# Packed rounds of the GNN kernel: type and loop counts at fixed PSUM columns, with the tile offsets folded into the relative node numbers

A Trainium2 kernel in raw Bass, reviewed for correctness before it was run.

## The reference

~~~python
import numpy as np
import jax
import jax.numpy as jnp
def _softmax(x, axis=-1):
    return jax.nn.softmax(x, axis=axis)
def _gelu(x):
    return jax.nn.gelu(x, approximate=True)
def _silu(x):
    return jax.nn.silu(x)
def _sigmoid(x):
    return jax.nn.sigmoid(x)
def _layernorm(x, axis=-1, eps=1e-05):
    m = jnp.mean(x, axis=axis, keepdims=True)
    v = jnp.var(x, axis=axis, keepdims=True)
    return (x - m) / jnp.sqrt(v + eps)
def _scatter_add(tgt, idx, src, axis=0):
    return tgt.at[idx].add(src)
def _segment_sum(src, seg, n):
    return jax.ops.segment_sum(src, seg, n)
kernel_name = 'mk_gnn_resnorm_d1_gnn_r8_119b18'
def setup_inputs(seed: int=0):
    np.random.seed(seed)
    _w = jnp.asarray
    def _rec_inputs():
        import jax
        import jax.numpy as jnp
        _gk = jax.random.key(seed)
        x = -0.0003713 + 1 * jax.random.normal(jax.random.fold_in(_gk, 1), (12500, 128), jnp.float32)
        _s = jax.random.randint(jax.random.fold_in(_gk, 2), (100000,), 0, 12500, jnp.int32)
        _d = jax.random.randint(jax.random.fold_in(_gk, 3), (100000,), 0, 12500, jnp.int32)
        _loop = jnp.arange(12500, dtype=jnp.int32)
        src = jnp.concatenate([_s, _d, _loop])
        dst = jnp.concatenate([_d, _s, _loop])
        _o = jnp.argsort(dst, stable=True)
        src = src[_o]
        dst = dst[_o]
        edge_type_8 = jax.random.randint(jax.random.fold_in(_gk, 12), (212500,), 0, 8, jnp.int32)
        return (x, src, dst, edge_type_8)
    x, src, dst, edge_type_8 = _rec_inputs()
    def _L0_gnn_setup():
        import jax, jax.numpy as jnp
        import numpy as np
        N_NODES = 12500
        N_EDGES = 75000
        HID = 128
        N_ETYPES = 8
        key = jax.random.key(seed)
        ks = jax.random.split(key, 10)
        s = 1.0 / np.sqrt(HID)
        return {'h': jax.random.normal(ks[0], (N_NODES, HID), dtype=jnp.float32), 'edge_index': jax.random.randint(ks[1], (2, N_EDGES), 0, N_NODES, dtype=jnp.int64), 'edge_type': jax.random.randint(ks[2], (N_EDGES,), 0, N_ETYPES, dtype=jnp.int64), 'message_W': jax.random.uniform(ks[3], (N_ETYPES, HID, HID), jnp.float32, -s, s), 'message_b': jax.random.uniform(ks[4], (N_ETYPES, HID), jnp.float32, -s, s), 'gru_w_ih': jax.random.uniform(ks[5], (3 * HID, HID), jnp.float32, -s, s), 'gru_w_hh': jax.random.uniform(ks[6], (3 * HID, HID), jnp.float32, -s, s), 'gru_b_ih': jax.random.uniform(ks[7], (3 * HID,), jnp.float32, -s, s), 'gru_b_hh': jax.random.uniform(ks[8], (3 * HID,), jnp.float32, -s, s)}
    _L0_gnn_all = _L0_gnn_setup()
    _L0_gnn_in = {k: v for k, v in _L0_gnn_all.items() if k in ('message_W', 'message_b', 'gru_w_ih', 'gru_w_hh', 'gru_b_ih', 'gru_b_hh')}
    del _L0_gnn_all
    return {'x': x, 'src': src, 'dst': dst, 'edge_type_8': edge_type_8, 'L0_gnn_message_W': _L0_gnn_in['message_W'], 'L0_gnn_message_b': _L0_gnn_in['message_b'], 'L0_gnn_gru_w_ih': _L0_gnn_in['gru_w_ih'], 'L0_gnn_gru_w_hh': _L0_gnn_in['gru_w_hh'], 'L0_gnn_gru_b_ih': _L0_gnn_in['gru_b_ih'], 'L0_gnn_gru_b_hh': _L0_gnn_in['gru_b_hh']}
def reference(x, src, dst, edge_type_8, L0_gnn_message_W, L0_gnn_message_b, L0_gnn_gru_w_ih, L0_gnn_gru_w_hh, L0_gnn_gru_b_ih, L0_gnn_gru_b_hh):
    import jax
    import jax.numpy as jnp
    def _L0_gnn_ref(h, edge_index, edge_type, message_W, message_b, gru_w_ih, gru_w_hh, gru_b_ih, gru_b_hh):
        import jax, jax.numpy as jnp
        import numpy as np
        N_NODES = 12500
        N_EDGES = 75000
        HID = 128
        N_ETYPES = 8
        num_nodes = h.shape[0]
        src, dst = (edge_index[0], edge_index[1])
        all_msgs = jnp.einsum('nh,thd->ntd', h, message_W) + message_b
        msg = all_msgs[src, edge_type]
        messages = jax.ops.segment_sum(msg, dst, num_segments=num_nodes)
        gi = messages @ gru_w_ih.T + gru_b_ih
        gh = h @ gru_w_hh.T + gru_b_hh
        i_r, i_z, i_n = jnp.split(gi, 3, axis=-1)
        h_r, h_z, h_n = jnp.split(gh, 3, axis=-1)
        r = jax.nn.sigmoid(i_r + h_r)
        z = jax.nn.sigmoid(i_z + h_z)
        n = jnp.tanh(i_n + r * h_n)
        return (1.0 - z) * n + z * h
    edge_index = jnp.stack([src, dst])
    x = _layernorm(x + _L0_gnn_ref(x, edge_index, edge_type_8, L0_gnn_message_W, L0_gnn_message_b, L0_gnn_gru_w_ih, L0_gnn_gru_w_hh, L0_gnn_gru_b_ih, L0_gnn_gru_b_hh), axis=-1)
    return x
_drawn_inputs = setup_inputs
def setup_inputs(seed=0):
    import zlib
    import numpy as np
    out = dict(_drawn_inputs(seed))
    spreads = {}
    factors = {'L0_gnn_gru_b_ih': 4.308, 'L0_gnn_gru_b_hh': 5.666}
    for name, (base, spread) in spreads.items():
        noise = np.random.default_rng([zlib.crc32(name.encode()), seed]).standard_normal(out[name].shape)
        drawn = base * np.exp(spread * noise) if base else spread * noise
        out[name] = jnp.asarray(drawn.astype(out[name].dtype))
    for name, factor in factors.items():
        out[name] = (out[name] * factor).astype(out[name].dtype)
    return out
~~~

## The kernel before

This version passed the check below.

Parts that the change does not touch are left out, as marked.

~~~python
from contextlib import ExitStack
import concourse.bass as bass
from concourse import mybir
P = 128
F32 = mybir.dt.float32
BF16 = mybir.dt.bfloat16
I32 = mybir.dt.int32
ALU = mybir.AluOpType
ACT = mybir.ActivationFunctionType
AX = mybir.AxisListType.X
EPS = 1e-5
NEWTON = 3
def gnn_kernel(nc, x, src, dst, etype, w_msg, b_msg, w_ih, w_hh, b_ih, b_hh, out):
    ds = bass.ds
    NODES, HID = x.shape
    EDGES = src.shape[0]
    TYPES = w_msg.shape[0]
    NODE_TILES = -(-NODES // P)
    NODE_LAST = NODES - (NODE_TILES - 1) * P
    GATE = 3 * HID
    SPAN = 16
    CODES = SPAN * TYPES
    WINDOW = 64
    LAG = 2
    EARLY = 11
    EARLY_GROUPS = (6, 6, 5)
    EARLY_START = (0, 6, 12)
    EARLY_ROUND = 17
    EARLY_TILES = EARLY * EARLY_ROUND
    EARLY_EDGES = EARLY_TILES * P
    ROW_TILES = 12
    ROW_EDGES = 1625
    ROW_SLOTS = ROW_TILES * P
    ROWS = -(-(EDGES - EARLY_EDGES) // ROW_EDGES)
    ROW_REST = EDGES - EARLY_EDGES - (ROWS - 1) * ROW_EDGES
    PACKED_TILES = ROWS * ROW_TILES
    GROUPS = (6, 5, 5)
    START = (0, 6, 11)
    ROUND = 16
    LAST_TILES = -(-ROW_REST // P)
    USED_TILES = (ROWS - 1) * ROW_TILES + LAST_TILES
    ROUNDS = EARLY + USED_TILES // ROUND
    PACKED_COLS = (ROUNDS - EARLY + 1) * ROUND
    TILES = EARLY_TILES + PACKED_COLS
    LAST = ROUNDS - 1
    COLUMN = EARLY_TILES - EARLY * ROUND
    SPARE_TILE = USED_TILES - 1
    SPARE_COL = EARLY_TILES + SPARE_TILE
    SPARE_SLOT = ROUND
    LAST_WINDOW_TILE = SPARE_TILE - GROUPS[2]
    LAST_ROW, LAST_ROW_SLOT = divmod(LAST_WINDOW_TILE, ROW_TILES)
    assert PACKED_TILES <= PACKED_COLS and SPARE_TILE == (ROUNDS - EARLY) * ROUND and LAST == NODE_TILES - 1 and HID == P
    assert GROUPS[1] < EARLY_GROUPS[1] and SPARE_SLOT < EARLY_ROUND and ROWS == LAST_ROW + 2 and LAST_ROW_SLOT * P >= 512
    LAST_BOUND = -1000.0 * (NODES + LAST_ROW) + LAST * P
    SAMPLE = 16
    REACH = (P + SPAN + SAMPLE) // SAMPLE
    GROUP_REACH = ((EARLY_GROUPS[0] - 1) * P + WINDOW - SPAN + SAMPLE) // SAMPLE
    SAMPLES = ROW_EDGES // SAMPLE + 1
    PART = ROW_EDGES + 2
    WIDE = (SAMPLES - 1 + GROUP_REACH) * SAMPLE + 1
    OVER = WIDE - ROW_EDGES
    LOOPS_MAX = 127
    STAGES = 7
    SRC_BITS, TYPE_BITS, NEXT_BITS = 14, 3, 4
    SHIFT = SRC_BITS + TYPE_BITS + NEXT_BITS
    assert NODES <= 1 << SRC_BITS and LOOPS_MAX < 1 << STAGES and OVER <= ROW_EDGES
    PIECE = ROW_EDGES // 6
    LOOSE = 96
    BLOCKS = -(-EDGES // (P * P))
    EDGE_TILES = -(-EDGES // P)
    FULL = EDGES // P - (BLOCKS - 1) * P
    REST = EDGES % P
    PAD_ROW = NODES + P
    ACC_ROWS = (NODE_TILES + 1) * P
    assert PAD_ROW < ACC_ROWS and NODES + WINDOW <= ACC_ROWS
    LOTS = (0, 36 * P, 57 * P, 78 * P, ACC_ROWS)
    N_MESSAGES_ZERO = 4
    PARTS = 3
    APPLIED = 3 * WINDOW
    TURNED = APPLIED + HID
    acc = nc.dram_tensor("message_rows", (ACC_ROWS, HID), F32, kind="Internal").ap()
    ctx = ExitStack()
    with ctx:
        def sb(name, shape, dt=F32):
            return ctx.enter_context(nc.sbuf_tensor(name, shape, dt))
        def pb(name):
            return ctx.enter_context(nc.psum_tensor(name, [P, 512], F32))
        def sem(name):
            return ctx.enter_context(nc.semaphore(name))
# ... lines 90 to 127 left out
        N_BAD = 20
# ... lines 129 to 153 left out
        bias_part = [sb(f"bias_part{n}", [1, 512], BF16) for n in range(PARTS)]
        bias_parts = sb("bias_parts", [P, 512], BF16)
        rows012 = sb("rows012", [P, P], BF16)
        zeros_f = sb("zeros_f", [P, 512])
        idx = sb("idx", [P, ROUND], I32)
        rows = sb("rows", [P, EARLY_ROUND, HID])
        rows_second = kinds_T[:, EARLY_TILES:TILES, :].rearrange("p t a -> p (t a)")[:, 0:EARLY_ROUND * HID].rearrange(
            "p (k d) -> p k d", d=HID)
        b_wide = rows_second[:, 0:TYPES, :].rearrange("p t d -> p (t d)")
        node_mask = [sb(f"node_mask{c}", [P, n, SPAN], BF16) for c, n in enumerate(EARLY_GROUPS)]
        type_mask = [sb(f"type_mask{c}", [P, n, P], BF16) for c, n in enumerate(EARLY_GROUPS)]
        onehot = [sb(f"onehot{c}", [P, n, CODES]) for c, n in enumerate(EARLY_GROUPS)]
        counts = sb("counts", [P, 3, WINDOW])
        messages_T = sb("messages_T", [P, ACC_ROWS])
        loops = sb("loops", [2 * TYPES, P], BF16)
        END_COLS = WINDOW + HID
        last_sums = messages_T[:, 0:TYPES * END_COLS].rearrange("p (t n) -> p t n", t=TYPES)
        last_x_turned = messages_T[:, TYPES * END_COLS:TYPES * END_COLS + P]
        last_x_tile = messages_T[:, TYPES * END_COLS + P:TYPES * END_COLS + P + HID]
        last_messages = messages_T[:, LAST * P:(LAST + 1) * P]
        assert TYPES * END_COLS + P + HID <= (EARLY + 4) * P
        def sets(name, cols, dt=F32):
            return [sb(f"{name}{s}", [P, cols], dt) for s in range(2)]
        x_next = sb("x_next", [P, HID])
# ... lines 178 to 196 left out
        G_COLS = BLOCKS * P
# ... lines 198 to 255 left out
        carried = sem("carried")
        rel_words_ready = sem("rel_words_ready")
        fields_ready = sem("fields_ready")
        fields_turned = sem("fields_turned")
        fields_copied = sem("fields_copied")
        tiles_first_ready = sem("tiles_first_ready")
        tiles_first_in = sem("tiles_first_in")
        packed_code_ready = sem("packed_code_ready")
        packed_offset_ready = sem("packed_offset_ready")
        loops_zero = sem("loops_zero")
        spread_ready = sem("spread_ready")
        gathered = [sem(f"gathered{k}") for k in range(EARLY_ROUND)]
        gathered_second = [sem(f"gathered_second{k}") for k in range(EARLY_ROUND)]
        idx_ready = [sem(f"idx_ready{c}") for c in range(3)]
        masks_ready = [sem(f"masks_ready{c}") for c in range(3)]
        onehot_ready = [sem(f"onehot_ready{c}") for c in range(3)]
        tiles_done = [sem(f"tiles_done{c}") for c in range(3)]
        sums_read = [sem(f"sums_read{c}") for c in range(3)]
        sums_copied = [sem(f"sums_copied{c}") for c in range(3)]
        counted = sem("counted")
# ... lines 276 to 330 left out
        N_FILLED = 3
        ROOT_STEPS = 3 + 2 * NEWTON
        PACK = ("rise", "differ", "first", "keep", "wrong", "worst", "shift", "next", "kinds", "low", "word",
                *(f"{name}{b}" for b in range(STAGES) for name in ("moves", "moved")),
                "src", "type", "next_kind", "shifts", "rel")
        AT = {name: 6 * (n + 1) for n, name in enumerate(PACK)}
        N_CONSTS = 7
        N_ZEROED = 9
        DST_DMAS, ROW_DMAS, N_WEIGHTS = 7, 4, 7
        N_TURNED = 4
        FIELDS = 4
        CHUNKS = ROW_TILES // 4
        FIELD_STEPS = {(EARLY - 3 + n // 6, n // 2 % 3): (n, n + 1) for n in range(0, 12, 2)}
        G_TURNS = [(a, b0, min(4, BLOCKS - b0)) for a in range(3) for b0 in range(0, BLOCKS, 4)]
        def load_flag(engine):
            engine.wait_ge(fits_ready, 1)
            return nc.values_load(fits[0:1, 0:1], engines=[engine.engine], min_val=0, max_val=1,
                                  skip_runtime_bounds_check_because="it is a product of comparisons")
        def early(r):
            return isinstance(r, int) and r < EARLY
        def groups(r):
            if early(r):
                return tuple((c, EARLY_GROUPS[c], EARLY_START[c]) for c in range(3))
            return tuple((c, GROUPS[c], START[c]) for c in range(3))
        def column(r, start):
            return r * EARLY_ROUND + start if early(r) else r * ROUND + (COLUMN + start)
        def packed(r, start):
            return r * ROUND + (start - EARLY * ROUND)
        def since(r, first):
            return not isinstance(r, int) or r >= first
        def of(j):
            return int(isinstance(j, int) and j == NODE_TILES - 1)
        def each_round(engine, body, packed_body):
            for r in range(EARLY + 1):
                body(r)
            with engine.Fori(EARLY + 1, LAST) as r:
                packed_body(r)
        def each_node_tile(engine, body):
            body(0)
            with engine.Fori(1, NODE_TILES) as j:
# ... lines 371 to 380 left out
        def rz_done(j):
            alone = NODE_TILES - 2
            return j + 1 + alone if isinstance(j, int) and j >= alone else (j + 1) * 2
        def wait_used(engine, semaphore, count):
            if not (isinstance(count, int) and count == 0):
                engine.wait_ge(semaphore, count)
        @block.sync
        def _(sp):
            def rows_of(values, a, b):
                return values[EARLY_EDGES + a * ROW_EDGES:EARLY_EDGES + b * ROW_EDGES].rearrange("(r c) -> r c", c=ROW_EDGES)
            def line(values, a, b):
                return values[a:b].rearrange("(p c) -> p c", p=1)
            def load_early(tile, values, block, done):
                n = min(P, EARLY_TILES - block * P)
                sp.dma_start(tile[0:n, block, :],
                             values[block * P * P:(block * P + n) * P].rearrange("(p e) -> p e", e=P)).then_inc(done, 16)
            whole, rest = ROWS - 1, EDGES - ROW_REST
            def load_rows(tile, values, done):
                sp.dma_start(tile[LOOSE:whole, 0:ROW_EDGES], rows_of(values, LOOSE, whole)).then_inc(done, 16)
                with nc.allow_non_contiguous_dma(reason="the edge that follows each row, once"):
# ... lines 401 to 581 left out
        def _(act):
# ... lines 583 to 586 left out
            act.wait_ge(src_turned, 1)
            copy(src_T[:, 0:EARLY_ROUND], turn[:, 0:EARLY_ROUND]).then_inc(src_ready, 1)
            copy(src_T[:, EARLY_ROUND:P], turn[:, EARLY_ROUND:P]).then_inc(src_ready, 1)
            with nc.allow_non_contiguous_dma(reason="the first dst of every early edge tile, once"):
                act.dma_start(first_early[0:1, :],
# ... lines 592 to 600 left out
            act.wait_ge(turned, 1)
            copy(rel_T[:, 0:EARLY_TILES], agg[1][:, 0:EARLY_TILES]).then_inc(turned_copied, 1)
            act.wait_ge(turned, 2)
            copy(kinds_T[:, 0:EARLY_TILES, 0], agg[2][:, 0:EARLY_TILES]).then_inc(turned_copied, 1)
# ... lines 605 to 609 left out
            for a in range(1, len(LOTS) - 1):
                n = (LOTS[a + 1] - LOTS[a]) // P
                copy(messages_T[:, LOTS[a]:LOTS[a + 1]].rearrange("p (n w) -> p n w", w=P),
                     zeros_f[:, 0:P].unsqueeze(1).broadcast_to([P, n, P])).then_inc(messages_zero, 1)
            act.wait_ge(turned, 3)
            copy(w_ih_T[:, :], gates[:, 0:GATE]).then_inc(turned_copied, 1)
            act.wait_ge(turned, 4)
            copy(w_hh_T[:, :], msg[:, 0:GATE]).then_inc(turned_copied, 1)
            def zero_sums(c):
                return copy(agg[c][:, :], zeros_f[:, :])
            def zero_counts():
                return copy(cnt[:, 0:3 * WINDOW], zeros_f[:, 0:3 * WINDOW])
            def next_indices(r, c, n, start):
                copy(idx[:, start:start + n], src_T[:, ds(column(r, start), n)]).then_inc(idx_ready[c], 1)
            def copy_sums(r, c):
                act.wait_ge(tiles_done[c], r + 1)
# ... lines 626 to 629 left out
                if isinstance(r, int) and r == LAST:
                    read.then_inc(sums_copied[c], 1)
                else:
                    read.then_inc(sums_read[c], 1)
                    act.wait_ge(sums_read[c], r + 1)
                    zero_sums(c).then_inc(sums_copied[c], 1)
            def copy_counts(r):
                act.wait_ge(counted, r + 1)
                wait_used(act, applied, r)
                if since(r, EARLY):
                    act.wait_ge(loops_added, r - (EARLY - 1))
                copy(counts[:, :, :], cnt[:, 0:3 * WINDOW].rearrange("p (c n) -> p c n", c=3)).then_inc(counts_read, 1)
                if since(r, 1):
                    copy_turned(r - 1)
                act.wait_ge(counts_read, r + 1)
                zero_counts().then_inc(counts_copied, 1)
            def copy_x_T(j):
                act.wait_ge(x_turned_ready, j + 1)
                wait_used(act, gates_ready, j)
                copy(x_T[:, :], x_turned[:, :]).then_inc(x_T_ready, 1)
            def copy_turned(j):
                if since(j, 1):
                    act.wait_ge(x_T_ready, j)
                if since(j, EARLY):
                    act.wait_ge(loop_x_ready[1], j - (EARLY - 1))
                copy(x_turned[:, :], xt).then_inc(x_turned_ready, 1)
            def copy_loops(r):
                act.wait_ge(loops_added, r - (EARLY - 2))
                if since(r, EARLY + 1):
                    act.wait_ge(spread_done[1], r - EARLY)
                copy(loops[:, :], loops_T[:, ds((r - 1) * P, P)]).then_inc(loops_ready, 1)
            def copy_messages(j, nodes_added):
                act.wait_ge(*nodes_added)
                wait_used(act, gates_ready, j)
                copy(messages[:, :], messages_T[:, ds(j * P, P)]).then_inc(messages_ready, 1)
            def finish_rz(j):
                s = of(j)
# ... lines 667 to 684 left out
            def copy_field(n):
                field, chunk = divmod(n, CHUNKS)
                END = EARLY_TILES + PACKED_TILES
# ... lines 688 to 690 left out
                copy(to.rearrange("p (r k) -> p k r", k=ROW_TILES)[:, 4 * chunk:4 * chunk + 4, :],
                     turn[:, 0:4 * ROWS].rearrange("p (k r) -> p k r", k=4)).then_inc(fields_copied, 1)
            def round_(r):
                if since(r, LAG + 1):
# ... lines 695 to 776 left out
        def _(dve):
# ... lines 778 to 828 left out
            for (i, a, b), (_, _, wide) in zip(pieces(ROW_EDGES), pieces(ROW_EDGES + 1)):
# ... lines 830 to 841 left out
                nc.vector.scalar_tensor_tensor(out=wrong, in0=moves_f[:, a + 1:b + 1], scalar=-1.0, in1=keep_f[:, a:b],
                                               op0=ALU.mult, op1=ALU.not_equal).then_inc(packing, 1)
                dve.wait_ge(packing, base + 4)
                nc.vector.tensor_reduce(extremes[0:ROWS, i:i + 1], wrong, AX, ALU.max).then_inc(packing, 1)
# ... lines 846 to 886 left out
                                    (12, 19, 0.0, ALU.is_lt), (19, N_BAD, LAST_BOUND, ALU.is_lt)):
                last = nc.vector.tensor_scalar(bad[:, a:b], extremes[:, a:b], limit, None, op)
            last.then_inc(bad_ready, 1)
            nc.vector.tensor_copy(iota_f[:, :], iota_i[:, :])
            step(nc.vector.tensor_copy(spare_f[:, :], spare_i[:, :]))
            nc.vector.tensor_copy(codes[:, 0:CODES], iota_f[:, :]).then_inc(codes_ready, 1)
            step(nc.vector.tensor_scalar(own_row[:, :], spare_f[:, :], float(-NODES), None, ALU.add))
            nc.vector.tensor_scalar(
                spread[:, :, :], iota_f[0:2 * TYPES, TYPES:2 * TYPES].unsqueeze(2).broadcast_to([2 * TYPES, TYPES, P]),
                own_row[0:2 * TYPES, 0:1], None, ALU.is_equal).then_inc(spread_ready, 1)
            dve.wait_ge(bad_summed, 1)
            step(nc.vector.tensor_reduce(bad_sum[0:1, 0:1], cnt[0:1, 0:N_BAD], AX, ALU.add))
            nc.vector.tensor_scalar(fits[0:1, 0:1], bad_sum[0:1, 0:1], 0.5, None, ALU.is_lt).then_inc(fits_ready, 1)
            def split_bias():
                done = [0]
                def bias_step(ins):
                    done[0] += 1
                    ins.then_inc(bias_steps, 1)
                    dve.wait_ge(bias_steps, done[0])
# ... lines 906 to 908 left out
                bias_step(nc.vector.tensor_copy(gate_bias[0:1, 3 * HID:4 * HID], bh_row[0:1, 2 * HID:GATE]))
                bias_step(nc.vector.tensor_copy(bias_part[0][0:1, :], gate_bias[0:1, :]))
                bias_step(nc.vector.tensor_tensor(bias_rest[0:1, :], gate_bias[0:1, :], bias_part[0][0:1, :], ALU.subtract))
                bias_step(nc.vector.tensor_copy(bias_part[1][0:1, :], bias_rest[0:1, :]))
                nc.vector.tensor_tensor(bias_part[2][0:1, :], bias_rest[0:1, :], bias_part[1][0:1, :],
                                        ALU.subtract).then_inc(bias_split, 1)
            def small_masks(r):
                wait_used(dve, counted, r)
                for c, n, start in groups(r):
                    cols = ds(column(r, start), n)
                    nc.vector.tensor_tensor(
                        node_mask[c][:, 0:n, :], rel_T[:, cols].unsqueeze(2).broadcast_to([P, n, SPAN]),
                        codes[:, 0:SPAN].unsqueeze(1).broadcast_to([P, n, SPAN]), ALU.is_equal)
                    nc.vector.tensor_tensor(
                        type_mask[c][:, 0:n, 0:2 * TYPES].rearrange("p n (a t) -> p n a t", t=TYPES),
                        kinds_T[:, cols, :].unsqueeze(3).broadcast_to([P, n, 2, TYPES]),
                        codes[:, 0:TYPES].unsqueeze(1).unsqueeze(1).broadcast_to([P, n, 2, TYPES]),
                        ALU.is_equal).then_inc(masks_ready[c], 1)
            def make_onehot(r, c):
                n, start = (EARLY_GROUPS[c], EARLY_START[c]) if early(r) else (GROUPS[c], START[c])
                wait_used(dve, tiles_done[c], r)
                nc.vector.tensor_tensor(
                    onehot[c][:, 0:n, :], code_T[:, ds(column(r, start), n)].unsqueeze(2).broadcast_to([P, n, CODES]),
                    codes[:, 0:CODES].unsqueeze(1).broadcast_to([P, n, CODES]),
                    ALU.is_equal).then_inc(onehot_ready[c], 1)
            def first_nodes(r):
                firsts = first_early if early(r) else first_packed
# ... lines 936 to 939 left out
            def add_messages(r, bank):
# ... lines 941 to 948 left out
                ins.then_inc(added, 1)
            def add_loops(r, nodes=None):
                nodes = nodes or first_nodes(r)
                dve.wait_ge(counts_copied, r + 1)
                for c, node in enumerate(nodes):
                    ins = nc.vector.tensor_tensor(loops_T[:, ds(node, WINDOW)], loops_T[:, ds(node, WINDOW)],
# ... lines 955 to 959 left out
            def loop_x(j, h):
# ... lines 961 to 969 left out
                nc.vector.tensor_tensor(
                    to[:, 4 * h:4 * h + 4, :], bank[:, :].rearrange("p (t n) -> p t n", t=4),
                    values.unsqueeze(1).broadcast_to([P, 4, P]), ALU.mult).then_inc(loop_x_ready[h], 1)
            def make_messages(j, due):
                dve.wait_ge(added, due)
# ... lines 975 to 1085 left out
            def take_nodes():
# ... lines 1087 to 1089 left out
                nc.vector.tensor_scalar(row_tiles_first[0:ROWS, :], shift_words[:, 0:ROW_SLOTS:P], row_first[0:ROWS, 0:1], None,
                                        ALU.add).then_inc(tiles_first_ready, 1)
                step(nc.vector.tensor_scalar(row_void[0:ROWS, :], iota_f[0:ROWS, 0:P], row_over[0:ROWS, 0:1], 1000.0,
                                             ALU.is_ge, ALU.mult))
                dve.wait_ge(packing, AT["rel"])
                over = rel_words[:, ROW_SLOTS - P:ROW_SLOTS]
                nc.vector.tensor_tensor(over, over, row_void[0:ROWS, :], ALU.add).then_inc(rel_words_ready, 1)
            def number_packed():
                dve.wait_ge(fields_copied, FIELDS * CHUNKS)
# ... lines 1099 to 1104 left out
                first = first_packed[0:1, 0:SPARE_TILE].rearrange("p (i k) -> p i k", k=ROUND)
                off = offset_packed[0:1, 0:SPARE_TILE].rearrange("p (i k) -> p i k", k=ROUND)
                for a, n in zip(START, GROUPS):
                    nc.vector.tensor_tensor(off[:, :, a:a + n], first[:, :, a:a + n],
                                            first[:, :, a:a + 1].broadcast_to([1, ROUNDS - EARLY, n]),
                                            ALU.subtract).then_inc(packed_offset_ready, 1)
                nc.vector.tensor_tensor(offset_packed[0:1, SPARE_TILE:SPARE_TILE + 1], first_packed[0:1, SPARE_TILE:SPARE_TILE + 1],
                                        first_packed[0:1, LAST_WINDOW_TILE:LAST_WINDOW_TILE + 1],
                                        ALU.subtract).then_inc(packed_offset_ready, 1)
                dve.wait_ge(packed_code_ready, 1)
            def mark_last_tile():
                cols, k = slice(SPARE_COL, SPARE_COL + 1), GROUPS[1]
                dve.wait_ge(counted, EARLY)
                nc.vector.tensor_tensor(
                    node_mask[1][:, k:k + 1, :], rel_T[:, cols].unsqueeze(2).broadcast_to([P, 1, SPAN]),
                    codes[:, 0:SPAN].unsqueeze(1).broadcast_to([P, 1, SPAN]), ALU.is_equal).then_inc(last_tile_ready, 1)
                nc.vector.tensor_tensor(
                    type_mask[1][:, k:k + 1, 0:2 * TYPES].rearrange("p n (a t) -> p n a t", t=TYPES),
                    kinds_T[:, cols, :].unsqueeze(3).broadcast_to([P, 1, 2, TYPES]),
                    codes[:, 0:TYPES].unsqueeze(1).unsqueeze(1).broadcast_to([P, 1, 2, TYPES]),
                    ALU.is_equal).then_inc(last_tile_ready, 1)
                dve.wait_ge(tiles_done[1], EARLY)
                nc.vector.tensor_tensor(
                    onehot[1][:, k:k + 1, :], code_T[:, cols].unsqueeze(2).broadcast_to([P, 1, CODES]),
                    codes[:, 0:CODES].unsqueeze(1).broadcast_to([P, 1, CODES]), ALU.is_equal).then_inc(last_tile_ready, 1)
            def prepare(r):
                if r == 1:
# ... lines 1132 to 1146 left out
            def round_(r):
                make_onehot(r, 1)
                make_onehot(r, 2)
                if since(r, LAG + 1):
                    finish_pre(r - LAG - 1)
                    finish_out(r - LAG - 1)
                if since(r, 1):
                    add_messages(r - 1, msg)
                if isinstance(r, int) and r == EARLY - 1:
                    dve.wait_ge(fields_turned, FIELDS * CHUNKS)
                    nc.vector.tensor_scalar(
                        loops_T[:, :].rearrange("p (n w) -> p n w", w=P),
                        codes[0:2 * TYPES, 0:P].unsqueeze(1).broadcast_to([2 * TYPES, ACC_ROWS // P, P]), 0.0, None,
                        ALU.mult).then_inc(loops_zero, 1)
                    dve.wait_ge(loops_zero, 1)
                if since(r, EARLY - 1):
                    add_loops(r)
                if since(r, EARLY + 1):
                    make_messages(r - LAG, r)
                if since(r, EARLY):
                    loop_x(r - 1, 0)
                    loop_x(r - 1, 1)
                if isinstance(r, int) and r == 1:
                    split_bias()
# ... lines 1171 to 1187 left out
            def last_round():
# ... lines 1189 to 1204 left out
                def add_window(c, bank, a, done):
                    into = messages_T[:, ds(nodes[c], WINDOW)]
                    nc.vector.tensor_tensor(into, into, bank[:, a:a + WINDOW], ALU.add).then_inc(done, 1)
                    dve.wait_ge(done, r + 1)
                dve.wait_ge(applied, r + 1)
# ... lines 1210 to 1235 left out
            with dve.Else():
# ... lines 1237 to 1247 left out
                STEPS = 6 + TYPES
# ... lines 1249 to 1283 left out
        def _(pe):
            extra = EARLY_TILES - P
            pe.wait_ge(consts, N_CONSTS)
            pe.wait_ge(src_f_ready, 1)
            nc.tensor.transpose(turn[:, 0:P], src_f[:, 0, :], ident[:, :]).then_inc(src_turned, 1)
            def turn_early(bank, values, done):
                nc.tensor.transpose(bank[:, 0:P], values[:, 0, :], ident[:, :])
                nc.tensor.transpose(bank[:, P:EARLY_TILES], values[0:extra, 1, :], ident[0:extra, 0:extra]).then_inc(done, 1)
            pe.wait_ge(src_f_ready, 2)
            nc.tensor.transpose(agg[0][:, 0:extra], src_f[0:extra, 1, :], ident[0:extra, 0:extra]).then_inc(src_turned, 1)
# ... lines 1294 to 1297 left out
            pe.wait_ge(bad_ready, 1)
            nc.tensor.matmul(cnt[:, 0:N_BAD], ones[:, :], bad[:, :], start=True, stop=True).then_inc(bad_summed, 1)
            pe.wait_ge(weights_in, N_WEIGHTS * 16)
            for bank, w in ((gates, w_ih_rows), (msg, w_hh_rows)):
                for a in range(3):
                    last = nc.tensor.transpose(bank[:, a * P:(a + 1) * P], w[:, a, :], ident[:, :])
                last.then_inc(turned, 1)
            pe.wait_ge(turned_copied, N_TURNED)
            pe.wait_ge(zeroed, N_ZEROED)
            pe.wait_ge(offset_ready, 1)
            def offsets(r):
                if isinstance(r, int) and r == EARLY:
                    pe.wait_ge(packed_offset_ready, 4)
                offs = []
                for c, n, start in groups(r):
                    values = offset_early if early(r) else offset_packed
                    a = column(r, start) if early(r) else packed(r, start)
                    _, group = nc.values_load_multi_w_load_instructions(
                        values[0:1, ds(a, n)], engines=[pe.engine], min_val=0, max_val=WINDOW - SPAN,
                        skip_runtime_bounds_check_because="checked on the chip before this path is taken")
                    offs.append(group)
                if isinstance(r, int) and r == LAST:
                    _, spare = nc.values_load_multi_w_load_instructions(
                        offset_packed[0:1, ds(SPARE_TILE, 1)], engines=[pe.engine], min_val=0, max_val=WINDOW - SPAN,
                        skip_runtime_bounds_check_because="checked on the chip before this path is taken")
                    offs.append(spare)
                return offs
            def count_tiles(r, offs):
                if isinstance(r, int) and r == 0:
                    pe.wait_ge(banks_zero, 1)
                else:
                    pe.wait_ge(counts_copied, r)
                for c, n, start in groups(r):
                    pe.wait_ge(masks_ready[c], r + 1)
                    for k in range(n):
                        last = nc.tensor.matmul(cnt[:, ds(offs[c][k] + c * WINDOW, SPAN)], type_mask[c][:, k, :],
                                                node_mask[c][:, k, :], start=False, stop=True, skip_group_check=True)
                if isinstance(r, int) and r == LAST:
                    pe.wait_ge(last_tile_ready, 2)
                    last = nc.tensor.matmul(cnt[:, ds(offs[3][0] + 2 * WINDOW, SPAN)], type_mask[1][:, GROUPS[1], :],
                                            node_mask[1][:, GROUPS[1], :], start=False, stop=True, skip_group_check=True)
                last.then_inc(counted, 1)
            def sum_tiles(r, c, offs):
                _, n, start = groups(r)[c]
                if not (isinstance(r, int) and r == 0):
                    pe.wait_ge(sums_copied[c], r)
                pe.wait_ge(onehot_ready[c], r + 1)
                second = isinstance(r, int) and r == 1
                for k in range(n):
# ... lines 1347 to 1355 left out
                if isinstance(r, int) and r == LAST and c == 2:
                    pe.wait_ge(last_tile_ready, 3)
                    pe.wait_ge(gathered[SPARE_SLOT], EARLY * 16)
                    last = nc.tensor.matmul(agg[2][:, ds(offs[3][0] * TYPES, CODES)], rows[:, SPARE_SLOT, :],
# ... lines 1360 to 1366 left out
            def apply_weights(r):
                loops_too = since(r, EARLY)
                pe.wait_ge(sums_copied[2], r + 1)
                pe.wait_ge(counts_copied, r + 1)
                wait_used(pe, added, r)
                if loops_too:
# ... lines 1373 to 1377 left out
                nc.tensor.matmul(msg[:, 0:APPLIED], b_type[:, :], counts[:, :, :].rearrange("p c n -> p (c n)"),
                                 start=False, stop=True, skip_group_check=True).then_inc(applied, 1)
            def turn_x(j):
                pe.wait_ge(x_in, (j + 1) * 16)
                pe.wait_ge(counts_copied, j + 1)
                nc.tensor.transpose(xt, x_next[:, :], ident[:, :]).then_inc(xt_ready, 1)
            def spread_loops(r, h):
                pe.wait_ge(loops_ready, r - (EARLY - 1))
                bank = turn
                if isinstance(r, int) and r > LAST:
                    pe.wait_ge(loop_x_ready[h], LAST - (EARLY - 1))
                    bank = cnt if h == 1 else turn
                elif isinstance(r, int) and r == LAST and h == 1:
                    pe.wait_ge(x_turned_ready, LAST + 1)
                    bank = cnt
                elif h == 1:
                    pe.wait_ge(loop_x_ready[0], r - (EARLY - 1))
                elif isinstance(r, int) and r == EARLY:
                    pe.wait_ge(spread_ready, 1)
                    pe.wait_ge(fields_copied, FIELDS * CHUNKS)
                else:
                    pe.wait_ge(loop_x_ready[1], r - EARLY)
                for t in range(4):
                    last = nc.tensor.matmul(bank[:, t * P:(t + 1) * P], spread[:, 4 * h + t, :], loops[:, :], start=True, stop=True)
                last.then_inc(spread_done[h], 1)
            def gates_from_x(j):
                bank, x_lhs = gates_of(j), x_T[:, :]
                if isinstance(j, int) and j == LAST:
# ... lines 1406 to 1416 left out
            def gates_from_messages(j):
                pe.wait_ge(messages_ready, j + 1)
                value = last_messages if isinstance(j, int) and j == LAST else messages[:, :]
                nc.tensor.matmul(gates_of(j)[:, 0:GATE], value, w_ih_T[:, :], start=False, stop=True).then_inc(gates_ready, 1)
            def make_gates(j):
                gates_from_x(j)
# ... lines 1423 to 1426 left out
                    pe.wait_ge(rel_words_ready, 1)
                else:
                    pe.wait_ge(fields_ready, (1, 0, 2, 3)[field])
                wait_used(pe, fields_copied, n)
                words = (src_words, rel_words, type_words, next_words)[field]
                for k in range(4):
                    a = (4 * chunk + k) * P
                    last = nc.tensor.transpose(turn[:, k * ROWS:(k + 1) * ROWS], words[:, a:a + P], ident[0:ROWS, 0:ROWS])
                last.then_inc(fields_turned, 1)
            def packed_round(r):
                offs = offsets(r)
                turn_x(r - 1)
                count_tiles(r, offs)
                sum_tiles(r, 0, offs)
                apply_weights(r - 1)
                sum_tiles(r, 1, offs)
                sum_tiles(r, 2, offs)
                spread_loops(r, 0)
                gates_from_x(r - LAG)
                spread_loops(r, 1)
                gates_from_messages(r - LAG)
            def round_(r):
# ... lines 1449 to 1451 left out
                if since(r, 1):
                    turn_x(r - 1)
                count_tiles(r, offs)
                for c in range(3):
                    sum_tiles(r, c, offs)
                    for n in FIELD_STEPS.get((r, c), ()) if isinstance(r, int) else ():
                        turn_field(n)
                    if c < 2 and since(r, EARLY):
                        spread_loops(r, c)
                if since(r, LAG):
                    make_gates(r - LAG)
            def last_round():
                r = LAST
                apply_weights(r - 1)
                offs = offsets(r)
                turn_x(r - 1)
                count_tiles(r, offs)
                sum_tiles(r, 0, offs)
                gates_from_x(r - LAG)
# ... lines 1471 to 1476 left out
                spread_loops(r + 1, 1)
                pe.wait_ge(counts_copied, r + 1)
                for c in range(2):
                    pe.wait_ge(sums_copied[c], r + 1)
# ... lines 1481 to 1487 left out
                nc.tensor.matmul(msg[:, 0:2 * WINDOW], b_type[:, :], counts[:, 0:2, :].rearrange("p c n -> p (c n)"),
                                 start=False, stop=True, skip_group_check=True).then_inc(applied, 1)
                sum_tiles(r, 2, offs)
                gates_from_x(r - 1)
# ... lines 1492 to 1498 left out
                nc.tensor.matmul(agg[1][:, 0:WINDOW], b_type[:, :], counts[:, 2, :], start=False, stop=True,
                                 skip_group_check=True).then_inc(last_applied, 1)
                gates_from_x(r)
                gates_from_messages(r)
# ... lines 1503 to 1545 left out
_INS = ['x', 'src', 'dst', 'edge_type_8', 'L0_gnn_message_W', 'L0_gnn_message_b', 'L0_gnn_gru_w_ih',
        'L0_gnn_gru_w_hh', 'L0_gnn_gru_b_ih', 'L0_gnn_gru_b_hh']
def kernel(**inputs):
# ... lines 1549 to 1554 left out
    for name in _INS:
        a = _np.ascontiguousarray(inputs[name])
        arrays[f"in_{name}_dram"] = a
        args.append(nc.dram_tensor(f"in_{name}_dram", a.shape, _mybir.dt.from_np(a.dtype), kind="ExternalInput").ap())
    args.append(nc.dram_tensor("out_dram", arrays["in_x_dram"].shape, _mybir.dt.float32, kind="ExternalOutput").ap())
# ... lines 1560 to 1563 left out
~~~

## The change

From round EARLY on, the per-tile offset inside a group's window is added once to `rel_T`, so a 64-wide node mask places every edge and the count matmuls write fixed columns of `cnt`. The first matmul of each group starts a fresh accumulation, so the scalar engine no longer clears the count columns in those rounds. The offsets reach all partitions through a one-row matmul with `ones` into `turn`, in three lots staged in bias rows that are no longer needed. The tensor engine also fetches a round's 16 offsets in one load and treats each group's first offset as the constant 0.

~~~diff
--- before.py
+++ after.py
@@ -159,9 +159,9 @@
         rows = sb("rows", [P, EARLY_ROUND, HID])
         rows_second = kinds_T[:, EARLY_TILES:TILES, :].rearrange("p t a -> p (t a)")[:, 0:EARLY_ROUND * HID].rearrange(
             "p (k d) -> p k d", d=HID)
         b_wide = rows_second[:, 0:TYPES, :].rearrange("p t d -> p (t d)")
-        node_mask = [sb(f"node_mask{c}", [P, n, SPAN], BF16) for c, n in enumerate(EARLY_GROUPS)]
+        node_mask = [sb(f"node_mask{c}", [P, n, WINDOW], BF16) for c, n in enumerate(EARLY_GROUPS)]
         type_mask = [sb(f"type_mask{c}", [P, n, P], BF16) for c, n in enumerate(EARLY_GROUPS)]
         onehot = [sb(f"onehot{c}", [P, n, CODES]) for c, n in enumerate(EARLY_GROUPS)]
         counts = sb("counts", [P, 3, WINDOW])
         messages_T = sb("messages_T", [P, ACC_ROWS])
@@ -261,10 +261,10 @@
         tiles_first_ready = sem("tiles_first_ready")
         tiles_first_in = sem("tiles_first_in")
         packed_code_ready = sem("packed_code_ready")
         packed_offset_ready = sem("packed_offset_ready")
-        loops_zero = sem("loops_zero")
-        spread_ready = sem("spread_ready")
+        offset_spread = sem("offset_spread")
+        offset_added = sem("offset_added")
         gathered = [sem(f"gathered{k}") for k in range(EARLY_ROUND)]
         gathered_second = [sem(f"gathered_second{k}") for k in range(EARLY_ROUND)]
         idx_ready = [sem(f"idx_ready{c}") for c in range(3)]
         masks_ready = [sem(f"masks_ready{c}") for c in range(3)]
@@ -341,8 +341,11 @@
         FIELDS = 4
         CHUNKS = ROW_TILES // 4
         FIELD_STEPS = {(EARLY - 3 + n // 6, n // 2 % 3): (n, n + 1) for n in range(0, 12, 2)}
         G_TURNS = [(a, b0, min(4, BLOCKS - b0)) for a in range(3) for b0 in range(0, BLOCKS, 4)]
+        offset_lots = [(row, a, min(row.shape[1], SPARE_TILE + 1 - a))
+                       for row, a in ((gate_bias, 0), (bias_rest, 512), (bi_row, 1024))]
+        assert offset_lots[-1][1] + offset_lots[-1][2] == SPARE_TILE + 1
         def load_flag(engine):
             engine.wait_ge(fits_ready, 1)
             return nc.values_load(fits[0:1, 0:1], engines=[engine.engine], min_val=0, max_val=1,
                                   skip_runtime_bounds_check_because="it is a product of comparisons")
@@ -637,13 +640,19 @@
                 act.wait_ge(counted, r + 1)
                 wait_used(act, applied, r)
                 if since(r, EARLY):
                     act.wait_ge(loops_added, r - (EARLY - 1))
-                copy(counts[:, :, :], cnt[:, 0:3 * WINDOW].rearrange("p (c n) -> p c n", c=3)).then_inc(counts_read, 1)
-                if since(r, 1):
+                if since(r, EARLY):
                     copy_turned(r - 1)
-                act.wait_ge(counts_read, r + 1)
-                zero_counts().then_inc(counts_copied, 1)
+                read = copy(counts[:, :, :], cnt[:, 0:3 * WINDOW].rearrange("p (c n) -> p c n", c=3))
+                if since(r, EARLY):
+                    read.then_inc(counts_copied, 1)
+                else:
+                    read.then_inc(counts_read, 1)
+                    if since(r, 1):
+                        copy_turned(r - 1)
+                    act.wait_ge(counts_read, r + 1)
+                    zero_counts().then_inc(counts_copied, 1)
             def copy_x_T(j):
                 act.wait_ge(x_turned_ready, j + 1)
                 wait_used(act, gates_ready, j)
                 copy(x_T[:, :], x_turned[:, :]).then_inc(x_T_ready, 1)
@@ -892,9 +901,9 @@
             nc.vector.tensor_copy(codes[:, 0:CODES], iota_f[:, :]).then_inc(codes_ready, 1)
             step(nc.vector.tensor_scalar(own_row[:, :], spare_f[:, :], float(-NODES), None, ALU.add))
             nc.vector.tensor_scalar(
                 spread[:, :, :], iota_f[0:2 * TYPES, TYPES:2 * TYPES].unsqueeze(2).broadcast_to([2 * TYPES, TYPES, P]),
-                own_row[0:2 * TYPES, 0:1], None, ALU.is_equal).then_inc(spread_ready, 1)
+                own_row[0:2 * TYPES, 0:1], None, ALU.is_equal).then_inc(codes_ready, 1)
             dve.wait_ge(bad_summed, 1)
             step(nc.vector.tensor_reduce(bad_sum[0:1, 0:1], cnt[0:1, 0:N_BAD], AX, ALU.add))
             nc.vector.tensor_scalar(fits[0:1, 0:1], bad_sum[0:1, 0:1], 0.5, None, ALU.is_lt).then_inc(fits_ready, 1)
             def split_bias():
@@ -914,12 +923,12 @@
                                         ALU.subtract).then_inc(bias_split, 1)
             def small_masks(r):
                 wait_used(dve, counted, r)
                 for c, n, start in groups(r):
-                    cols = ds(column(r, start), n)
+                    cols, wide = ds(column(r, start), n), SPAN if early(r) else WINDOW
                     nc.vector.tensor_tensor(
-                        node_mask[c][:, 0:n, :], rel_T[:, cols].unsqueeze(2).broadcast_to([P, n, SPAN]),
-                        codes[:, 0:SPAN].unsqueeze(1).broadcast_to([P, n, SPAN]), ALU.is_equal)
+                        node_mask[c][:, 0:n, 0:wide], rel_T[:, cols].unsqueeze(2).broadcast_to([P, n, wide]),
+                        codes[:, 0:wide].unsqueeze(1).broadcast_to([P, n, wide]), ALU.is_equal)
                     nc.vector.tensor_tensor(
                         type_mask[c][:, 0:n, 0:2 * TYPES].rearrange("p n (a t) -> p n a t", t=TYPES),
                         kinds_T[:, cols, :].unsqueeze(3).broadcast_to([P, n, 2, TYPES]),
                         codes[:, 0:TYPES].unsqueeze(1).unsqueeze(1).broadcast_to([P, n, 2, TYPES]),
@@ -1110,15 +1119,23 @@
                                             ALU.subtract).then_inc(packed_offset_ready, 1)
                 nc.vector.tensor_tensor(offset_packed[0:1, SPARE_TILE:SPARE_TILE + 1], first_packed[0:1, SPARE_TILE:SPARE_TILE + 1],
                                         first_packed[0:1, LAST_WINDOW_TILE:LAST_WINDOW_TILE + 1],
                                         ALU.subtract).then_inc(packed_offset_ready, 1)
+                dve.wait_ge(packed_offset_ready, 4)
+                for row, a, n in offset_lots:
+                    nc.vector.tensor_copy(row[0:1, 0:n], offset_packed[0:1, a:a + n]).then_inc(packed_offset_ready, 1)
                 dve.wait_ge(packed_code_ready, 1)
+                for lot, (_, a, n) in enumerate(offset_lots):
+                    cols = slice(EARLY_TILES + a, EARLY_TILES + a + n)
+                    dve.wait_ge(offset_spread, lot + 1)
+                    nc.vector.tensor_tensor(rel_T[:, cols], rel_T[:, cols], turn[:, 0:n], ALU.add).then_inc(offset_added, 1)
+                dve.wait_ge(offset_added, len(offset_lots))
             def mark_last_tile():
                 cols, k = slice(SPARE_COL, SPARE_COL + 1), GROUPS[1]
                 dve.wait_ge(counted, EARLY)
                 nc.vector.tensor_tensor(
-                    node_mask[1][:, k:k + 1, :], rel_T[:, cols].unsqueeze(2).broadcast_to([P, 1, SPAN]),
-                    codes[:, 0:SPAN].unsqueeze(1).broadcast_to([P, 1, SPAN]), ALU.is_equal).then_inc(last_tile_ready, 1)
+                    node_mask[1][:, k:k + 1, :], rel_T[:, cols].unsqueeze(2).broadcast_to([P, 1, WINDOW]),
+                    codes[:, 0:WINDOW].unsqueeze(1).broadcast_to([P, 1, WINDOW]), ALU.is_equal).then_inc(last_tile_ready, 1)
                 nc.vector.tensor_tensor(
                     type_mask[1][:, k:k + 1, 0:2 * TYPES].rearrange("p n (a t) -> p n a t", t=TYPES),
                     kinds_T[:, cols, :].unsqueeze(3).broadcast_to([P, 1, 2, TYPES]),
                     codes[:, 0:TYPES].unsqueeze(1).unsqueeze(1).broadcast_to([P, 1, 2, TYPES]),
@@ -1153,13 +1170,12 @@
                 if since(r, 1):
                     add_messages(r - 1, msg)
                 if isinstance(r, int) and r == EARLY - 1:
                     dve.wait_ge(fields_turned, FIELDS * CHUNKS)
-                    nc.vector.tensor_scalar(
+                    step(nc.vector.tensor_scalar(
                         loops_T[:, :].rearrange("p (n w) -> p n w", w=P),
                         codes[0:2 * TYPES, 0:P].unsqueeze(1).broadcast_to([2 * TYPES, ACC_ROWS // P, P]), 0.0, None,
-                        ALU.mult).then_inc(loops_zero, 1)
-                    dve.wait_ge(loops_zero, 1)
+                        ALU.mult))
                 if since(r, EARLY - 1):
                     add_loops(r)
                 if since(r, EARLY + 1):
                     make_messages(r - LAG, r)
@@ -1308,15 +1324,20 @@
             def offsets(r):
                 if isinstance(r, int) and r == EARLY:
                     pe.wait_ge(packed_offset_ready, 4)
                 offs = []
+                if early(r):
+                    for c, n, start in groups(r):
+                        _, group = nc.values_load_multi_w_load_instructions(
+                            offset_early[0:1, ds(column(r, start), n)], engines=[pe.engine], min_val=0, max_val=WINDOW - SPAN,
+                            skip_runtime_bounds_check_because="checked on the chip before this path is taken")
+                        offs.append(group)
+                    return offs
+                _, every = nc.values_load_multi_w_load_instructions(
+                    offset_packed[0:1, ds(packed(r, 0), ROUND)], engines=[pe.engine], min_val=0, max_val=WINDOW - SPAN,
+                    skip_runtime_bounds_check_because="checked on the chip before this path is taken")
                 for c, n, start in groups(r):
-                    values = offset_early if early(r) else offset_packed
-                    a = column(r, start) if early(r) else packed(r, start)
-                    _, group = nc.values_load_multi_w_load_instructions(
-                        values[0:1, ds(a, n)], engines=[pe.engine], min_val=0, max_val=WINDOW - SPAN,
-                        skip_runtime_bounds_check_because="checked on the chip before this path is taken")
-                    offs.append(group)
+                    offs.append((0, *every[start + 1:start + n]))
                 if isinstance(r, int) and r == LAST:
                     _, spare = nc.values_load_multi_w_load_instructions(
                         offset_packed[0:1, ds(SPARE_TILE, 1)], engines=[pe.engine], min_val=0, max_val=WINDOW - SPAN,
                         skip_runtime_bounds_check_because="checked on the chip before this path is taken")
@@ -1329,13 +1350,17 @@
                     pe.wait_ge(counts_copied, r)
                 for c, n, start in groups(r):
                     pe.wait_ge(masks_ready[c], r + 1)
                     for k in range(n):
-                        last = nc.tensor.matmul(cnt[:, ds(offs[c][k] + c * WINDOW, SPAN)], type_mask[c][:, k, :],
-                                                node_mask[c][:, k, :], start=False, stop=True, skip_group_check=True)
+                        if early(r):
+                            last = nc.tensor.matmul(cnt[:, ds(offs[c][k] + c * WINDOW, SPAN)], type_mask[c][:, k, :],
+                                                    node_mask[c][:, k, 0:SPAN], start=False, stop=True, skip_group_check=True)
+                        else:
+                            last = nc.tensor.matmul(cnt[:, c * WINDOW:(c + 1) * WINDOW], type_mask[c][:, k, :],
+                                                    node_mask[c][:, k, :], start=k == 0, stop=True, skip_group_check=True)
                 if isinstance(r, int) and r == LAST:
                     pe.wait_ge(last_tile_ready, 2)
-                    last = nc.tensor.matmul(cnt[:, ds(offs[3][0] + 2 * WINDOW, SPAN)], type_mask[1][:, GROUPS[1], :],
+                    last = nc.tensor.matmul(cnt[:, 2 * WINDOW:3 * WINDOW], type_mask[1][:, GROUPS[1], :],
                                             node_mask[1][:, GROUPS[1], :], start=False, stop=True, skip_group_check=True)
                 last.then_inc(counted, 1)
             def sum_tiles(r, c, offs):
                 _, n, start = groups(r)[c]
@@ -1392,9 +1417,10 @@
                     bank = cnt
                 elif h == 1:
                     pe.wait_ge(loop_x_ready[0], r - (EARLY - 1))
                 elif isinstance(r, int) and r == EARLY:
-                    pe.wait_ge(spread_ready, 1)
+                    pe.wait_ge(codes_ready, 2)
+                    pe.wait_ge(offset_added, len(offset_lots))
                     pe.wait_ge(fields_copied, FIELDS * CHUNKS)
                 else:
                     pe.wait_ge(loop_x_ready[1], r - EARLY)
                 for t in range(4):
@@ -1432,8 +1458,13 @@
                 for k in range(4):
                     a = (4 * chunk + k) * P
                     last = nc.tensor.transpose(turn[:, k * ROWS:(k + 1) * ROWS], words[:, a:a + P], ident[0:ROWS, 0:ROWS])
                 last.then_inc(fields_turned, 1)
+            def spread_offsets():
+                for lot, (row, _, n) in enumerate(offset_lots):
+                    pe.wait_ge(packed_offset_ready, 5 + lot)
+                    wait_used(pe, offset_added, lot)
+                    nc.tensor.matmul(turn[:, 0:n], ones[0:1, :], row[0:1, 0:n], start=True, stop=True).then_inc(offset_spread, 1)
             def packed_round(r):
                 offs = offsets(r)
                 turn_x(r - 1)
                 count_tiles(r, offs)
@@ -1457,8 +1488,10 @@
                     for n in FIELD_STEPS.get((r, c), ()) if isinstance(r, int) else ():
                         turn_field(n)
                     if c < 2 and since(r, EARLY):
                         spread_loops(r, c)
+                if isinstance(r, int) and r == EARLY - 1:
+                    spread_offsets()
                 if since(r, LAG):
                     make_gates(r - LAG)
             def last_round():
                 r = LAST
~~~

## The check

The check is the build for the chip, then a run in the instruction-level simulator with its race detector on. The run must end, and the outputs must be finite and agree with the reference within bounds. The ways it can end:

A. it passes
B. a data race: two accesses to the same memory (SBUF, PSUM or DRAM) that nothing orders, a PSUM bank conflict among them
C. a semaphore race: a wait that different increments can meet, or an increment or clear that is not ordered with a wait and can change what the wait sees
D. deadlock or hang: instructions wait on each other for ever, whether the build finds the cycle, the simulator stops, or the run times out
E. NaN or inf turns up in an output or on the way
F. wrong values: finite, but they differ from the reference by more than the check allows
G. a read of memory that was never written or still holds another tile's data, or an access out of bounds
H. the build refuses the kernel: no space, an operand or instruction that the hardware rules do not allow, or a check of the builder such as low-precision accumulation
I. the chip stops the program with an error

## The review, before the run

**Sizes.** EDGES = 212500 gives EARLY_TILES 187, ROWS 117, USED_TILES 1393, ROUNDS 98, SPARE_TILE 1392 and TILES 1595. The lots are 512 + 512 + 369 = 1393 if `bi_row` is 384 wide, so the new assert holds. The last lot ends at column 187 + 1392 = 1579 = SPARE_COL, so the spare tile receives its offset, measured from tile 1387, the first tile of the last group 2. `every` at r = 97 reads tiles 1376 to 1391.

**`cnt` accumulation.** `start=k == 0` clears the written bits of the whole bank, as the Trainium skill's PSUM page says, but not the data. The three groups run one after another, so group c is complete when c+1 clears its bits. The spare matmul (`start=False`) follows group 2 in the same columns, whose bits are still set. `spread_loops` already puts four `start=True` matmuls in one bank and has it read afterwards. All 192 columns and 128 partitions are overwritten each packed round, so dropping `zero_counts()` leaves nothing stale.

**`cnt` ordering.** The wait in `turn_x` suggests that `xt` shares this bank. `copy_counts` waits `counted` r+1, copies `xt`, then reads the counts, and that last read increments `counts_copied`. PE waits for it in both `turn_x` and `count_tiles`. The count stays at one per round, through zeroing before EARLY and through the read afterwards. Before the change `counts_copied` also came after `copy_turned`, so no new cycle arises there. `counts_read` now stops at 11, and the only visible waits on it are in the early branch.

**`rel_T`.** ACT's field copies are ordered by `dve.wait_ge(fields_copied, FIELDS * CHUNKS)`. The code computation is ordered by `packed_code_ready`, which is waited before the first add. Masks read after `dve.wait_ge(offset_added, len(offset_lots))`. Valid values stay within 15 + 48 = 63. Void slots carry 1000 and cannot fall into 0..63. The padding of the last row is built in hidden lines, but, to match no mask column, it only needs to be negative or at least 64.

**`turn`.** PE's first lot waits `packed_offset_ready` 5, which follows the DVE wait on all field copies. Each later lot waits for the preceding add. `spread_loops(EARLY, 0)` waits for all three adds.

**Semaphores.** `packed_offset_ready` is 3 + 1 + 3 = 7 from one engine in order, and the waits are 4, 5, 6 and 7. `codes_ready` reaches 2 from DVE, with `spread` second. The zeroing of `loops_T` still waits, now through `step`.

**Scratch rows.** `split_bias` runs in round 1, and its visible readers of the three rows are DVE instructions. The copies come many rounds later on the same engine, behind its wait for `packed_offset_ready` 4, which its own later instructions raise. They also turn the register-load offsets into matmul operands.

**Masks.** Early rounds write and read only `0:SPAN`. Packed rounds write all 64 columns of the slots used. Slot 5 of group 1 is written by `mark_last_tile` after `counted` 11.

**Least trust: the handshake in round 10.** PE blocks in `spread_offsets` after `sum_tiles(10, 2)` and before `make_gates(8)`. DVE must therefore reach `number_packed` without needing gates 8 and after `make_onehot(10, 2)`. The call site is hidden. The `fields_turned` wait in DVE round 10 would be redundant if `number_packed` came earlier, so it belongs near the end of that round, before `small_masks(11)`. DVE round 10 finishes only tile 7, whose gates PE made in round 9. ACT's field copies must largely keep pace with PE round 9, because `turn_field` waits `fields_copied` n. The producer of `packed_code_ready` must not need gates 8 either, and nothing visible says it does.

**Build.** The masks add 17 × 48 × 2 = 1632 bytes per partition. Reuse of rows and the exchange of two semaphores for two suggest tight budgets. `ones` must be fp32 to match the rows; its use with `bad` and the default dtype of `sb` suggest that it is. A 16-value register load needs no more live registers than before.

Chances: A 73%, B 4%, C 2%, D 8%, E 1%, F 4%, G 1%, H 6%, I 1%.

Forecast: A

## The result

The version passed the check. It also gave the right result on a Trainium2 chip.

## An earlier try

An earlier version of this change failed with a data race:

~~~text
PsumBankConflict: PSUM bank conflict (core 0): PE WRITE(cnt) and the earlier Activation READ(cnt) both use PSUM bank 3, partitions 0-31, and nothing orders them: the earlier instruction is Activation instruction #1560 and engine PE is only synchronized with Activation instructions through #1559. Two engines may not access one 2048-byte PSUM bank within the same 32-partition quadrant at the same time, reads included and whether or not their bytes overlap (here partitions 0-127 on Activation and 0-127 on PE): the bank is one single-ported RAM per partition and the hardware does not arbitrate. On trn2 the NEFF runs to completion and NRT reports TRAINIUM_NC_ERROR_TYPE_PSUM_COLLISION (NRT_EXEC_COMPLETED_WITH_ERR, code 1004), a colliding read can return corrupted data and a colliding Activation or DVE write is mostly dropped; measured for every pairing of a PE write, an Activation read or write and a DVE read or write in one block, clean across quadrants and across banks. Order the two with a semaphore wait, or put them on different banks. (neuron-cc's scheduler fences such pairs, in a pass concourse does not run; Tile serializes the accesses to each PSUM bank.)
[cut]
~~~

From that version to this one:

~~~diff
--- before.py
+++ after.py
@@ -635,22 +635,23 @@
                 else:
                     read.then_inc(sums_read[c], 1)
                     act.wait_ge(sums_read[c], r + 1)
                     zero_sums(c).then_inc(sums_copied[c], 1)
             def copy_counts(r):
                 act.wait_ge(counted, r + 1)
                 wait_used(act, applied, r)
                 if since(r, EARLY):
                     act.wait_ge(loops_added, r - (EARLY - 1))
+                if since(r, EARLY):
+                    copy_turned(r - 1)
                 read = copy(counts[:, :, :], cnt[:, 0:3 * WINDOW].rearrange("p (c n) -> p c n", c=3))
                 if since(r, EARLY):
                     read.then_inc(counts_copied, 1)
-                    copy_turned(r - 1)
                 else:
                     read.then_inc(counts_read, 1)
                     if since(r, 1):
                         copy_turned(r - 1)
                     act.wait_ge(counts_read, r + 1)
                     zero_counts().then_inc(counts_copied, 1)
             def copy_x_T(j):
                 act.wait_ge(x_turned_ready, j + 1)
                 wait_used(act, gates_ready, j)
~~~

## Why

The version passed the check and gave the right result on a Trainium2 chip. The earlier try shows one place where the change had failed.

**Last read of the `cnt` bank.** In packed rounds PE may write `cnt` again once `counts_copied` has risen, through `pe.wait_ge(counts_copied, j + 1)` in `turn_x` and `pe.wait_ge(counts_copied, r)` in `count_tiles`. The increment therefore must not sit ahead of ACT's last read of that bank.

ACT makes two reads there. One copies `counts` and the other, in `copy_turned`, copies `xt`. The line that defines `xt` is not printed, but the tool message fits `xt` lying in this bank: PE was "only synchronized with Activation instructions through #1559", and the next instruction, #1560, was an "Activation READ(cnt)".

The earlier try incremented on the counts read and then called `copy_turned(r - 1)`. This version calls it first, then makes the counts read and its `read.then_inc(counts_copied, 1)`.

In early rounds the old order is still safe, because `zero_counts().then_inc(counts_copied, 1)` comes after both reads. Dropping the clear in packed rounds removed the instruction that had closed the sequence.

**No new cycle from that order.** Before the change `counts_copied` also came after `copy_turned`, with its waits on `x_T_ready` and `loop_x_ready[1]`. The `xt` data is ready by then, because PE runs `turn_x(r - 1)` before `count_tiles(r)` and ACT first waits `counted` r + 1.

**Accumulation without a clear.** `start=k == 0` clears the written bits of the whole bank but keeps its data, as the Trainium skill's "PSUM — Partial Sum Buffer" states. The loop finishes group c before group c + 1 clears the bits, so no open sum is lost. Each group writes all of its 64 columns, so no old count survives. The spare matmul uses `start=False` right after group 2 in the same columns, so it adds. Interleaved groups, or `start=True` on the spare, would have lost counts without an error (not run).

**Offsets added once, at the right time.** `dve.wait_ge(packed_code_ready, 1)` stands before the adds into `rel_T`. `sum_tiles` still uses the register offsets, so codes made from shifted values would have counted the offset twice or, past the 16-node span, matched no code (not run). Valid nodes reach at most 15 + 48 = 63, which fits the 64-wide mask. The first offset of each group is that tile's own first node minus itself, so the constant 0 is exact. SPARE_TILE + 1 is 1393, split 512 + 512 + 369, so the spare tile is covered.

**The handshake over `turn`.** `packed_offset_ready` rises to 4 on the subtractions and to 5, 6 and 7 on the staging copies. PE waits for `5 + lot`. Each later lot also waits for the previous add, and `spread_loops` at `r == EARLY` waits for `len(offset_lots)` adds. That last wait states the order directly; `count_tiles(EARLY)` stands before it on PE and already waits for masks that have to be made after the adds.

**What stays open.** The call of `number_packed`, the instruction that raises `packed_code_ready`, the dtype of `ones` and the padding of the last row stand in lines that are left out. The pass shows that they fit for this input. No run shows what the change does to the time.

## On a chip

Little is left open, since this version also gave the right result on a Trainium2 chip. By the PSUM skill page, data and written bits persist from the kernel that ran before, and the printed code meets this in packed rounds by first writing every count column with a `start=True` matmul. How many chip runs or starting states were tried is not shown.

## The review in hindsight

The forecast was right. The step that decided it was "copies `xt`, then reads the counts, and that last read increments `counts_copied`". It inferred the shared bank from the wait in `turn_x`, and the race of the earlier try turns on exactly this order. The comparison "Before the change `counts_copied` also came after `copy_turned`" then closed the matching deadlock question from printed lines.

There is one real looseness. For the last row's padding the review says "it only needs to be negative or at least 64". For the value after the add that is enough. A padding value of -1 would become 47 with an offset of 48 and fall inside the new 64-wide mask. A value from 16 to 63, which the old 16-wide mask ignored, could also be matched now. The condition has to be stated on the shifted value. The padding itself is built in lines left out, and the pass shows no harm from it here.

Naming the handshake of round 10 as the least trusted place was reasonable, since the call site is not printed.

## What to carry to other kernels

When a change removes the last instruction of a sequence, such as a clear of a PSUM bank, find every other access that the engine makes to that bank and move the release increment to the one that is now last. Count by bank and not by columns: a read of other columns of the bank in the same 32-partition quadrant collides just the same. When `start=True` replaces a clear, check that groups sharing the bank run one after another and that every column and partition read later is written.
